# A change to a kernel

A Trainium2 kernel in raw Bass. Each change is traced through the code before it is run; then its result is given, and at the end why.

## The inputs

From the reference program:

~~~python
kernel_name = 'mk_flamingo_gated_d2_seqx_r8_421dc9'
~~~

The reference program's inputs, by name, type and shape:

~~~text
x: float32 [4, 256, 256]
ctx_1024: float32 [4, 256, 128]
mask_BxS2_bf1: bool [4, 256]
g_xattn: float32 [2]
g_ffn: float32 [2]
L0_xattn_in_proj_w: float32 [256, 128]
L0_xattn_conv_w: float32 [256, 1, 4]
L0_xattn_conv_b: float32 [256]
L0_xattn_x_proj_w: float32 [40, 256]
L0_xattn_dt_proj_w: float32 [256, 8]
L0_xattn_dt_proj_b: float32 [256]
L0_xattn_A_log: float32 [256, 16]
L0_xattn_D: float32 [256]
L0_ffn_gate_w: float32 [64, 256]
L0_ffn_wg: float32 [64, 256, 96]
L0_ffn_wu: float32 [64, 256, 96]
L0_ffn_wd: float32 [64, 96, 256]
L1_xattn_Wq: float32 [256, 2048]
L1_xattn_Wk: float32 [128, 1024]
L1_xattn_Wv: float32 [128, 1024]
L1_xattn_Wo: float32 [2048, 256]
L1_ffn_w1: float32 [1024, 256]
L1_ffn_b1: float32 [1024]
L1_ffn_ln_g: float32 [1024]
L1_ffn_ln_b: float32 [1024]
L1_ffn_w2: float32 [256, 1024]
L1_ffn_b2: float32 [256]
~~~

## The kernel

This version passes the check below. Parts that the changes do not touch are left out, as marked.

~~~python
from contextlib import ExitStack
import concourse.bass as bass
from concourse import mybir
ALU = mybir.AluOpType
ACT = mybir.ActivationFunctionType
AX = mybir.AxisListType
F32 = mybir.dt.float32
F32R = mybir.dt.float32r
BF16 = mybir.dt.bfloat16
I32 = mybir.dt.int32
U32 = mybir.dt.uint32
U8 = mybir.dt.uint8
P = 128
class Chain:
    def __init__(self, engine, sem):
        self.engine, self.sem, self.base, self.n = engine, sem, 0, 0
# ... lines 17 to 19 left out
    def wait(self, back=0):
# ... lines 21 to 24 left out
B, L, H, DM = 4, 256, 256, 128
NT = B * L // P
NS, NCONV, DTR = 16, 4, 8
DT = H // P
E, K, CAP, I = 64, 8, 64, 96
# ... lines 30 to 35 left out
GROUP = 4
RING = 4
NG = E // GROUP
# ... lines 39 to 41 left out
def build_program(nc, t, out):
    with ExitStack() as ctx:
# ... lines 44 to 48 left out
        ps = ctx.enter_context(nc.psum_tensor("ps", [P, 8, 512], F32))
# ... lines 50 to 55 left out
        through = sb("through", [P, P], BF16)
# ... lines 57 to 70 left out
        idx_x = sb("idx_x", [P, NG * 2], I32)
# ... lines 72 to 86 left out
        share = ebuf[:, 6 * H:8 * H].rearrange("p (c e) -> p c e", c=NT)
# ... lines 88 to 130 left out
        mqk, nvo, folded = [], [], []
        for pair, name in ((mqk, "mqk"), (nvo, "nvo")):
# ... lines 133 to 136 left out
        mqk = [m[:].rearrange("p n (a b) -> p n a b", a=2) for m in mqk]
        with ExitStack() as high_scope:
            eo_hi = sb("eo_hi", [P, 2, 2, H], F32R, high_scope)
        w1T = sb("w1T", [P, 2, FI], BF16)
        with ExitStack() as low_scope:
            eo_lo = sb("eo_lo", [P, 2, 2, H], F32R, low_scope)
# ... lines 143 to 148 left out
        results = [xn[:, 4:6, :], xn[:, 6:8, :], pexp[:].rearrange("p (q n) e -> p q (n e)", q=2)]
# ... lines 150 to 171 left out
        slot_tok = spent[:, 1536:1536 + NG * 2]
        slot_share = spent[:, 1568:1568 + 2 * RING].rearrange("p (s q) -> p s q", s=RING)
# ... lines 174 to 182 left out
        def gate_up_slot(g):
            if g == NG - 1:
# ... lines 185 to 192 left out
        G = sb("G", [P, 2, K, H])
# ... lines 194 to 201 left out
        qT = [sb(f"qT{k}", [P, 2, L], F32R) for k in range(2)]
# ... lines 203 to 220 left out
        xnT3 = [sb(f"xnT3_{k}", [P, 2, 2, L], F32R) for k in range(2)]
# ... lines 222 to 270 left out
        d_eo = [sem(f"d_eo{k}") for k in range(3)]
# ... lines 272 to 274 left out
        wabs_ready, summed, wtern_ready = sem("wabs_ready"), sem("summed"), sem("wtern_ready")
        wternT_in_psum, wternT_ready, mask_ready = sem("wternT_in_psum"), sem("wternT_ready"), sem("mask_ready")
        xeT_in_psum, xeT_ready, gu_done = sem("xeT_in_psum"), sem("xeT_ready"), sem("gu_done")
        sg_ready, hg_ready, turned_h = sem("sg_ready"), sem("hg_ready"), sem("turned_h")
        hT_ready, down_done, eo_ready = sem("hT_ready"), sem("down_done"), sem("eo_ready")
        d_gath = [[sem(f"d_gath{cc}{half}") for half in range(2)] for cc in range(2)]
        eo_hi_ready, eo_lo_ready = sem("eo_hi_ready"), sem("eo_lo_ready")
        combined, ve3_ready, rstd3_ready = sem("combined"), sem("ve3_ready"), sem("rstd3_ready")
        xn3_ready, xnT3_in_psum, xnT3_hi, xnT3_ready = (sem("xn3_ready"), sem("xnT3_in_psum"), sem("xnT3_hi"),
                                                        sem("xnT3_ready"))
        c_hi, c_ready, rows_ready = sem("c_hi"), sem("c_ready"), sem("rows_ready")
        q_done, q_hi, q_ready = sem("q_done"), sem("q_hi"), sem("q_ready")
        s_done, s_masked, p_exp, p_inv, p_ready = (sem("s_done"), sem("s_masked"), sem("p_exp"), sem("p_inv"),
                                                   sem("p_ready"))
        pT_in_psum, pT_ready = sem("pT_in_psum"), sem("pT_ready")
        av_done, o_hi, o_ready, o_added = sem("av_done"), sem("o_hi"), sem("o_ready"), sem("o_added")
        x3_ready = sem("x3_ready")
        f_var = [sem("f_var0"), sem("f_var1")]
        f_root = [sem("f_root0"), sem("f_root1")]
        f_q, f_qT_in_psum, f_qT, f_h_done = sem("f_q"), sem("f_qT_in_psum"), sem("f_qT"), sem("f_h_done")
        f_h, f_silu, f_hn, f_scaled = sem("f_h"), sem("f_silu"), sem("f_hn"), sem("f_scaled")
        f_act = sem("f_act")
        f_hq, f_hqT_in_psum, f_hqT, f_y, f_out = (sem("f_hq"), sem("f_hqT_in_psum"), sem("f_hqT"), sem("f_y"),
                                                  sem("f_out"))
        f_mean = sem("f_mean")
        f_front, f_back = sem("f_front"), sem("f_back")
        f_gated, f_rest, f_last = sem("f_gated"), sem("f_rest"), sem("f_last")
        comb_steps, ln_steps = sem("comb_steps"), sem("ln_steps")
        def feeds(slot):
            return [(f, slot - NH * (f + 1)) for f in range(B - 1) if 0 <= slot - NH * (f + 1) <= 27]
        block = ctx.enter_context(nc.Block())
        def wait_count(engine, s, n):
            if not isinstance(n, int) or n > 0:
# ... lines 308 to 313 stand in the diff
        def _(sp_):
            dma = sp_.dma_start
            dma(ctx_tm[:], t["ctx_1024"].rearrange("b (c p) d -> p (b c) d", p=P)).then_inc(d_ctx, 16)
            with nc.allow_non_contiguous_dma(reason="a few hundred values"):
                dma(win[:], t["L0_xattn_in_proj_w"].rearrange("(t p) d -> p t d", p=P)).then_inc(d_win, 16)
                dma(convw[:], t["L0_xattn_conv_w"].rearrange("(t p) a k -> p t (a k)", p=P)).then_inc(d_win, 16)
                dma(xpw[:], t["L0_xattn_x_proj_w"]).then_inc(d_small, 16)
                dma(dtw[:], t["L0_xattn_dt_proj_w"].rearrange("(t p) r -> p t r", p=P)).then_inc(d_small, 16)
                dma(gw_nat[:], t["L0_ffn_gate_w"]).then_inc(d_small, 16)
                dma(convb[:], t["L0_xattn_conv_b"].rearrange("(t p) -> p t", p=P)).then_inc(d_small, 16)
                dma(dtb[:], t["L0_xattn_dt_proj_b"].rearrange("(t p) -> p t", p=P)).then_inc(d_small, 16)
                dma(dskip[:], t["L0_xattn_D"].rearrange("(t p) -> p t", p=P)).then_inc(d_small, 16)
                dma(alog[:], t["L0_xattn_A_log"].rearrange("(t p) n -> p t n", p=P)).then_inc(d_small, 16)
                dma(gates[:, 0:2], t["g_xattn"].partition_broadcast(P)).then_inc(d_small, 16)
                dma(gates[:, 2:4], t["g_ffn"].partition_broadcast(P)).then_inc(d_small, 16)
            dma(x[:], t["x"].rearrange("b (c p) h -> p (b c) h", p=P)).then_inc(d_x, 16)
            dma(mk8[:].rearrange("p b l -> p (b l)"),
                t["mask"].rearrange("b l -> (b l)").partition_broadcast(P)).then_inc(d_mask, 16)
            sp_.wait_ge(zeros_ready, 1)
            dma(xrows[B * L:B * L + 1], zeros[:]).then_inc(d_zero, 16)
            dma(eout[SLOTS:SLOTS + 1], zeros[:, 0:H]).then_inc(d_zero, 16)
            def gate_up_load(g):
                slot = gate_up_slot(g)
                if g == RING:
                    sp_.wait_ge(wqT_in_psum, NKV)
                elif RING < g < NG - 1:
                    sp_.wait_ge(gu_done, g - RING + (g > 2 * RING))
# ... lines 341 to 344 left out
            def down_load(g):
                slot = g % RING if g < NG - 1 else RING
                if RING <= g < NG - 1:
                    sp_.wait_ge(down_done, g - RING + 1)
                dma(down_weights(slot)[0:I], t["L0_ffn_wd"][g * GROUP:g * GROUP + GROUP].rearrange("e i h -> i e h"))\
                    .then_inc(d_w[slot] if g < RING else down_landed[slot][0] if slot < RING else d_ffn, 16)
            for g in range(RING):
                gate_up_load(g)
                down_load(g)
            sp_.wait_ge(d_zero, 32)
            sp_.wait_ge(dt_ready, 2)
            sp_.wait_ge(dtlow_ready, 3)
            sp_.wait_ge(mask_ready, 1)
            dma(wk, t["L1_xattn_Wk"]).then_inc(d_kv, 16)
            dma(wvv, t["L1_xattn_Wv"]).then_inc(d_kv, 16)
            for j in range(2):
                dma(wq[:, :, j, :], t["L1_xattn_Wq"][P * j:P * j + P, :].rearrange("p (g n) -> p g n", g=NKV))\
                    .then_inc(d_qo, 16)
            dma(wo[:], t["L1_xattn_Wo"].rearrange("(h p) n -> p h n", p=P)).then_inc(d_qo, 16)
            gate_up_load(NG - 1)
            down_load(NG - 1)
            for hb in range(2):
                sp_.wait_ge(xn_ready, 4 * hb + 4)
                dma(xrows[512 * hb:512 * hb + 512, 0:H].rearrange("(c p) h -> p c h", p=P),
                    xn[:, 4 * hb:4 * hb + 4, :]).then_inc(d_rows, 16)
                sp_.wait_ge(chosen_ready, 2 * hb + 2)
                dma(xrows[512 * hb:512 * hb + 512, H:].rearrange("(c p) e -> p c e", p=P),
                    share[:, 4 * hb:4 * hb + 4, :]).then_inc(d_rows, 16)
            sp_.wait_ge(mn_done, NKV)
            sp_.wait_ge(d_ffn, 48)
# ... lines 375 to 381 stand in the diff
            for g in range(NG + 2):
                if g < RING:
                    gate_up_load(g + RING + 1)
                elif RING < g < NG - 1 - RING:
                    gate_up_load(g + RING)
                if 0 <= g - 2 < NG - 1 - RING:
                    down_load(g - 2 + RING)
                if g > 1:
                    put(g - 2)
            sp_.wait_ge(down_done, NG)
            sp_.wait_ge(combined, 2)
            for dst, name in ((b1v, "L1_ffn_b1"), (lng, "L1_ffn_ln_g"), (lnb, "L1_ffn_ln_b"), (b2v, "L1_ffn_b2")):
                dma(dst, t[name].partition_broadcast(P)).then_inc(d_kv, 16)
            out_rows = out.rearrange("b (c p) h -> b p c h", p=P)
            for b in range(B):
                if b + 1 < B:
                    sp_.wait_ge(f_out, b + 1)
                    dma(out_rows[b], yb).then_inc(d_out, 16)
            for k in range(2):
                sp_.wait_ge(f_out, B + k)
                dma(out_rows[B - 1][:, k], yb[:, k]).then_inc(d_out, 16)
            sp_.wait_ge(d_out, 16 * B + 16)
            for k in range(3):
                sp_.wait_ge(d_eo[k], 16 * ((NG + 2 - k) // 3))
            sp_.wait_ge(d_zero, 32)
        @block.gpsimd
        def _(pool):
# ... lines 409 to 444 left out
            def normal_rows(c):
                pool.wait_ge(rstd_ready, 2)
                nc.gpsimd.tensor_scalar(xn[:, c, :], x[:, c, :], mv[:, c, 0:1], rstd[:, c:c + 1],
                                        ALU.subtract, ALU.mult).then_inc(xn_ready, 1)
# ... lines 449 to 476 left out
            def take_rows(g):
                if g >= RING:
                    pool.wait_ge(hg_ready, g - RING + 1)
# ... lines 480 to 490 left out
            for g in range(RING, NG):
                take_rows(g)
            def gather(b, cc, k):
                if cc == 0 and k == 0:
# ... lines 495 to 497 left out
                col = K * (2 * b + cc) + k
                nc.gpsimd.indirect_dma_start(
                    G[:, cc, k, :], None, eout,
                    bass.IndirectOffsetOnAxis(ap=idx_g[:, col:col + 1], axis=0),
                    bounds_check=SLOTS, oob_is_err=False).then_inc(d_gath[cc][2 * k // K], 16)
# ... lines 503 to 536 left out
            for k in range(3):
                pool.wait_ge(d_eo[k], 16 * ((NG + 2 - k) // 3))
# ... lines 539 to 585 left out
        def _(act):
# ... lines 587 to 589 left out
            for k in range(2):
                act.wait_ge(ctxT_in_psum, k + 1)
                A(ctxT[:, 2 * k:2 * k + 2, PAD:], bank(k).rearrange("p (b l) -> p b l", b=2), ACT.Copy)\
                    .then_inc(ctxT_ready, 1)
            act.wait_ge(winT_in_psum, 1)
            A(winT[:, 1, 0, :], bank(4)[:, 0:P], ACT.Copy).then_inc(winT_ready, 1)
            act.wait_ge(winT_in_psum, 2)
            A(winT[:, 0], bank(5).rearrange("p (k e) -> p k e", k=NCONV), ACT.Copy).then_inc(winT_ready, 1)
            act.wait_ge(d_small, 144)
            def gate_rows(hb):
                for c in range(4 * hb, 4 * hb + 4):
                    A(sz[:, c, :], x[:, c, :], ACT.Silu, scale=rstd[:, c:c + 1], bias=nmr[:, c:c + 1])
# ... lines 602 to 612 left out
            for rows in (slice(64, 128), slice(0, 32)):
                A(split[rows, :], xdbl[rows, :], ACT.Copy).then_inc(split_high, 1)
            A(tg[:], gates[:], ACT.Tanh).then_inc(tg_ready, 1)
            A(amat[:], alog[:], ACT.Exp).then_inc(tg_ready, 1)
            for d in range(DT):
# ... lines 618 to 620 left out
                A(sp[2 * d + 1][:], sp[2 * d][:], ACT.Exp, scale=-1.0).then_inc(sp_exp, 1)
# ... lines 622 to 627 left out
            def decay(hb, m, j):
# ... lines 629 to 632 left out
                A(bank(d).rearrange("p (b l) -> p b l", b=2)[:, :, 1:],
                  dtv[:, d, 512 * hb:512 * hb + 512].rearrange("p (b l) -> p b l", b=2)[:, :, 1:],
                  ACT.Exp, scale=amat[:, d, bass.ds(2 * m + j // 2, 1)]).then_inc(da_ready, 1)
            def copy_b(hb, m, k):
                act.wait_ge(b_spread, 16 * hb + 2 * m + k + 1)
                wait_count(act, pool_dbu, 32 * hb + 2 * (2 * m + k) - 2)
                A(brow[:, k, :], bank(4), ACT.Copy).then_inc(b_copied, 1)
# ... lines 640 to 644 left out
            def rows_turned(hb, k):
                act.wait_ge(xnT_in_psum, 2 * hb + k + 1)
                A(dtv[:, k, 512 * hb:512 * hb + 512], bank(6 + k if hb else 5), ACT.Copy).then_inc(xnT_ready, 1)
# ... lines 648 to 650 left out
            def take_folded(n):
                g, k = n % NKV, 1 - n // NKV
                act.wait_ge(mn_done, n + 1)
                A((mqk, nvo)[k][0][:, 2 * g:2 * g + 2].rearrange("p a b c -> p (a b c)" if k == 0 else "p a b -> p (a b)"),
                  bank((n + 2) % 4), ACT.Copy)
                A(folded[k][:, 2 * g:2 * g + 2].rearrange("p a b -> p (a b)"), bank((n + 2) % 4), ACT.Copy)\
# ... lines 657 to 674 left out
            for n, k in enumerate((2, 3, 0, 1)):
                act.wait_ge(kvT_in_psum, n + 1)
                dst = (wkT, wvT)[k // 2]
                A(dst[:, 4 * (k % 2):4 * (k % 2) + 4, :].rearrange("p a b -> p (a b)"), bank(k), ACT.Copy)\
# ... lines 679 to 687 left out
            def turned_wq(g):
# ... lines 689 to 691 left out
                A(wqT[:, g % 2].rearrange("p a b -> p (a b)"), bank(6 + g % 2), ACT.Copy).then_inc(wqT_ready, 1)
            turned_wq(0)
            for g in range(NKV):
                if g + 1 < NKV:
                    turned_wq(g + 1)
                if g == 1:
                    act.wait_ge(idx_in_psum, 1)
                    act.wait_ge(cum_read, 2)
                    A(pos, counts, ACT.Copy).then_inc(pos_ready, 1)
                if g == 5:
                    act.wait_ge(idx_in_psum, 2)
                take_folded(NKV + g)
            def turn(g):
                act.wait_ge(xeT_in_psum, g + 1)
                wait_count(act, gu_done, g - 1)
                A(xeT[:, g % 2].rearrange("p q k c -> p (q k c)"), bank(g % 2), ACT.Copy).then_inc(xeT_ready, 1)
            def gate(g):
                act.wait_ge(gu_done, g + 1)
                wait_count(act, hg_ready, g - 1)
                A(sg[:, g % 2], bank(2 + g % 2)[:, 0:4 * I].rearrange("p (q i) -> p q i", q=2)[:, :, 0:I], ACT.Silu)\
                    .then_inc(sg_ready, 1)
            def turned_rows(g):
                act.wait_ge(turned_h, g + 1)
                wait_count(act, down_done, g - 1)
                A(hT[:, g % 2, :], ps[0:I, 6, 0:2 * P], ACT.Copy).then_inc(hT_ready, 1)
            def take_out(g):
                act.wait_ge(down_done, g + 1)
                act.wait_ge(hg_ready, g + 1)
                wait_count(act, d_eo[g % 3], 16 * (g // 3))
                wait_count(act, eo_lo_ready, g - 1)
                for q in range(2):
                    last = A(results[g % 3][:, q, :], ps[:, 4 + g % 2, H * q:H * q + H], ACT.Copy,
                             scale=slot_share[:, g % RING, q:q + 1])
                last.then_inc(eo_ready, 1)
# ... lines 726 to 731 stand in the diff
            for g in range(NG):
                if g + 2 < NG:
                    turn(g + 2)
                if g + 1 < NG:
                    gate(g + 1)
# ... lines 737 to 743 stand in the diff
                dst = w1T[:, k, :] if k < 2 else w2T[:, 4 * k - 8:4 * k - 4, :].rearrange("p a b -> p (a b)")
                A(dst, bank((k + 1) % 4).bitcast(BF16), ACT.Copy).then_inc(wternT_ready, 1)
            def context_high(b):
                wait_count(act, s_done, NH * (b - 1))
                A(cT[0][:, b % 2], ctxT[:, b, PAD:], ACT.Copy).then_inc(c_hi, 1)
            def context_rows(b):
# ... lines 750 to 762 stand in the diff
                wait_count(act, p_ready, i - 1)
                for tt in range(2):
                    last = A(pr[:, h % 2, tt, :], sneg[:, h % 2, tt, :], ACT.Exp, scale=-1.0,
                             bias=smin[:, h % 2, tt:tt + 1], accum_out=psum_[:, h % 2, tt:tt + 1])
                last.then_inc(p_exp, 1)
            def turned_p(b, h):
                i = NH * b + h
                act.wait_ge(pT_in_psum, i + 1)
                wait_count(act, av_done, i - 1)
                A(pT[:, h % 2].rearrange("p a b -> p (a b)"), bank(4), ACT.Copy).then_inc(pT_ready, 1)
            def o_high(b, h):
                i = NH * b + h
                act.wait_ge(av_done, i + 1)
                wait_count(act, o_added, i - 1)
                A(oT[0][:, h % 2], bank(3 + 2 * (h % 2))[:, 0:L], ACT.Copy).then_inc(o_hi, 1)
            def preload(at, function):
                A(spare_act[:, at:at + 1], mhalf[:, 0:1], function)
            def turned(f):
                act.wait_ge(f_qT_in_psum, f + 1)
                A(xqT, bank(2).bitcast(BF16)[:, 0:2 * H], ACT.Copy).then_inc(f_qT, 1)
            def silu(f, k):
                act.wait_ge(f_h, 2 * f + k + 1)
                wait_count(act, f_act, 6 * f)
                A(tanhs[k], hbuf[:, k, :], ACT.Tanh, scale=0.5).then_inc(f_silu, 1)
            def gelu(f, k):
                act.wait_ge(f_gated, 2 * f + k + 1)
                A(hbuf[:, k, :], hbuf[:, k, :], ACT.Gelu, scale=0.5, accum_out=fsum[:, k:k + 1]).then_inc(f_act, 1)
# ... lines 790 to 798 left out
            def turned_hidden(f, k):
                act.wait_ge(f_hqT_in_psum, 2 * f + k + 1)
                A(hqT[:, FI * k:FI * k + FI], bank(7 - 5 * k).bitcast(BF16), ACT.Copy).then_inc(f_hqT, 1)
            def tail_turned(k):
                act.wait_ge(f_qT_in_psum, B + k)
                A(xqT[:, H * k:H * k + H], bank(k).bitcast(BF16)[:, 0:H], ACT.Copy).then_inc(f_qT, 1)
            def tail_tanh(k, n):
                act.wait_ge(f_h, 2 * B - 2 + 2 * k + n + 1)
                act.wait_ge(f_act, 6 * B - 6)
                A(tanhs[k][:, 512 * n:512 * n + 512], hbuf[:, k, 512 * n:512 * n + 512], ACT.Tanh, scale=0.5)\
                    .then_inc(f_silu, 1)
            def tail_gelu(k, n):
                act.wait_ge(f_gated, 2 * B - 2 + 2 * k + n + 1)
                part = hbuf[:, k, 512 * n:512 * n + 512]
                A(part, part, ACT.Gelu, scale=0.5, accum_out=fhalf[:, k, n:n + 1]).then_inc(f_act, 1)
            def tail_deviation(k):
                act.wait_ge(f_mean, B + k)
                act.wait_ge(f_act, 6 * B - 6 + 3 * k + 2)
                A(squared, hbuf[:, k, :], ACT.Square, bias=fmean[:, k:k + 1], accum_out=fdev[:, k:k + 1])\
                    .then_inc(f_act, 1)
            def tail_squares(k):
                act.wait_ge(f_hn, 2 * B - 2 + k + 1)
                act.wait_ge(f_act, 6 * B + k)
                A(squared, hbuf[:, k, :], ACT.Square, accum_out=fsq[:, k:k + 1]).then_inc(f_act, 1)
            def tail_rounded(n):
                act.wait_ge(f_scaled, 2 * B - 2 + n + 1)
                A(hq[:, 512 * n:512 * n + 512], hbuf[:, 0, 512 * n:512 * n + 512], ACT.Copy, bias=-MAGIC)\
                    .then_inc(f_hq, 1)
            def tail_turned_hidden(n):
                act.wait_ge(f_hqT_in_psum, 2 * B - 2 + n + 1)
# ... lines 829 to 837 stand in the diff
                if 3 <= slot < NH * B + 3:
                    turned_p((slot - 3) // NH, (slot - 3) % NH)
                if b + 1 < B:
                    if h == 13:
                        context_high(b + 1)
                for f, at in feeds(slot):
                    if at == 9 and f < B - 2:
                        turned(f)
                    if at == (12 if f < B - 2 else 10):
                        silu(f, 1)
                    if at == 12 and f == B - 2:
                        gelu(f, 0)
                        gelu(f, 1)
                    if at == 18 and f < B - 2:
                        squares(f, 1)
                    if at == 22 and f < B - 2:
                        turned_hidden(f, 0)
                    if at == (22 if f < B - 2 else 20):
                        turned_hidden(f, 1)
                if 4 <= slot < NH * B + 4:
                    o_high((slot - 4) // NH, (slot - 4) % NH)
                if slot + 2 < NH * B:
                    q_high((slot + 2) // NH, (slot + 2) % NH)
                for f, at in feeds(slot):
                    if at == 8 and f == B - 2:
# ... lines 863 to 875 left out
                if b + 1 < B:
                    if h == 13:
                        norm_high(b + 1)
                    if h == 14:
                        context_rows(b + 1)
# ... lines 881 to 911 left out
        def _(pe):
# ... lines 913 to 1139 left out
            def gate_up(g):
# ... lines 1141 to 1146 left out
                wait_count(pe, hg_ready, g - 1)
# ... lines 1148 to 1150 left out
                            last = pe.matmul(ps[CAP * e:CAP * e + CAP, 2 + g % 2, 2 * I * q:2 * I * q + 2 * I]
                                             .rearrange("p (w i) -> p w i", w=2),
                                             xeT[:, g % 2, q, k, CAP * e:CAP * e + CAP],
                                             gate_up_weights(slot)[:, :, 2 * q + e, I * k:I * k + I],
                                             start=(k == 0), stop=(k == 1))
                last.then_inc(gu_done, 1)
            def turn_h(g):
                pe.wait_ge(hg_ready, g + 1)
                wait_count(pe, hT_ready, g)
                for q in range(2):
                    last = pe.transpose(ps[0:I, 6, P * q:P * q + P], hg[:, g % 2, q, :], ident[:])
                last.then_inc(turned_h, 1)
            def down(g):
                slot = g % RING if g < NG - 1 else RING
                if RING <= g < NG - 1:
                    pe.wait_ge(down_landed[slot][0], down_landed[slot][1] + 16 * (g // RING))
                pe.wait_ge(hT_ready, g + 1)
                wait_count(pe, eo_ready, g - 1)
                for q in range(2):
                    for e in range(2):
                        last = pe.matmul(ps[CAP * e:CAP * e + CAP, 4 + g % 2, H * q:H * q + H],
                                         hT[:, g % 2, P * q + CAP * e:P * q + CAP * e + CAP],
                                         down_weights(slot)[0:I, 2 * q + e, :], start=True, stop=True)
                last.then_inc(down_done, 1)
            pe.wait_ge(mn_copied, 2 * NKV)
# ... lines 1176 to 1181 stand in the diff
                                             (eo_hi, eo_lo)[n][:, g % 2, q, :], start=(g + q + tt + n == 0),
                                             stop=(g == NG - 1 and q + tt + n == 3))
                last.then_inc(summed, 1)
            def turn_ternary(k):
                if k % 2 == 0:
                    pe.wait_ge(wtern_ready, k // 2 + 1)
                src = wtern[k // 2]
                for j in range(8):
                    if k < 2:
                        part, at = src[:, H * j + P * k:H * j + P * k + P], P * j
                    else:
                        part = src[:, FI * (j % 2) + P * (4 * (k - 2) + j // 2):][:, 0:P]
                        at = H * (j // 2) + P * (j % 2)
                    last = pe.transpose(bank((k + 1) % 4).bitcast(BF16)[:, at:at + P], part, identb[:])
                last.then_inc(wternT_in_psum, 1)
            pe.wait_ge(idx_x_ready, 2)
            turn_rows(0)
            gate_up(0)
            for g in range(NG + 3):
                if g + 1 < NG:
                    turn_rows(g + 1)
                if 0 < g < NG:
                    gate_up(g)
                if g == 0:
                    pe.wait_ge(wabs_ready, 1)
                    pe.matmul(ps[:, 7, 0:2], ones[:], wabs[:], start=True, stop=True).then_inc(summed, 1)
                if 1 <= g < NG + 1:
# ... lines 1209 to 1220 stand in the diff
                return pe.matmul(o, lhs[1], rhs[0], start=False, stop=stop)
# ... lines 1222 to 1244 stand in the diff
                i = NH * b + h
                pe.wait_ge(q_ready, i + 1)
                if h == 0:
                    pe.wait_ge(c_ready, b + 1)
                wait_count(pe, s_masked, i)
                for tt in range(2):
                    last = mm3(ps[:, 1, L * tt:L * tt + L],
                               [q[:, h % 2, P * tt:P * tt + P] for q in qT], [v[:, b % 2] for v in cT], True, True)
                last.then_inc(s_done, 1)
            def turn_p(b, h):
                i = NH * b + h
                pe.wait_ge(p_ready, i + 1)
                wait_count(pe, pT_ready, i)
                for st in range(2):
                    for tt in range(2):
                        last = pe.transpose(ps[:, 4, L * st + P * tt:L * st + P * tt + P],
                                            pn[:, h % 2, tt, P * st:P * st + P], ident[:])
                last.then_inc(pT_in_psum, 1)
            def values(b, h):
                i = NH * b + h
                pe.wait_ge(pT_ready, i + 1)
                if h == 0:
                    pe.wait_ge(rows_ready, b + 1)
                wait_count(pe, o_ready, i - 1)
                for st in range(2):
# ... lines 1270 to 1272 left out
            def project(b, h):
# ... lines 1274 to 1277 left out
                for tt in range(2):
                    last = mm3(ps[:, 6, H * tt:H * tt + H], [v[:, h % 2, P * tt:P * tt + P] for v in oT],
# ... lines 1280 to 1315 left out
            def tail_turn_in(k):
                pe.wait_ge(f_q, B + k)
                pe.wait_ge((q_ready, s_masked)[k], NH * B)
# ... lines 1319 to 1399 left out
        def _(dve):
# ... lines 1401 to 1410 left out
            def taps(hb, between):
                dve.wait_ge(conv_done, hb + 1)
                found = bank(2 + hb).rearrange("p (b l) -> p b l", b=2)
                total = du[:, 1, 512 * hb:512 * hb + 512].rearrange("p (b l) -> p b l", b=2)
                chain.link(V.tensor_scalar(total, found, convw[:, 1, PAD:PAD + 1], None, ALU.mult))
                between()
                for k in range(PAD - 1, 0, -1):
                    back = PAD - k
                    chain.link(V.scalar_tensor_tensor(total[:, :, back:], found[:, :, 0:L - back], convw[:, 1, k:k + 1],
                                                      total[:, :, back:], ALU.mult, ALU.add))
                V.scalar_tensor_tensor(total[:, :, PAD:], found[:, :, 0:L - PAD], convw[:, 1, 0:1],
# ... lines 1422 to 1457 left out
            chain.link(V.tensor_tensor(rest[64:128, :], xdbl[64:128, :], split[64:128, :], ALU.subtract))
            chain.link(V.tensor_copy(split[64:128, :], rest[64:128, :]))
            chain.link(V.tensor_tensor(rest[96:128, :], rest[96:128, :], split[96:128, :], ALU.subtract))
# ... lines 1461 to 1466 left out
            for d in range(DT):
                dve.wait_ge(sp_u, d + 1)
                chain.step(V.scalar_tensor_tensor(sp[2 * d + 1][:], sp[2 * d][:], -1.0, sp[2 * d + 1][:],
                                                  ALU.add, ALU.subtract))
            chain.wait()
            for d in range(DT):
                dve.wait_ge(sp_ln, d + 1)
                chain.link(V.tensor_tensor(dtv[:, d], dtv[:, d], sp[2 * d + 1][:], ALU.subtract))
# ... lines 1475 to 1524 left out
            def lower_logits(hb):
# ... lines 1526 to 1528 left out
                V.tensor_tensor(lsub[:], logits, nmax[:].unsqueeze(2).to_broadcast([P, 4, E]), ALU.subtract)\
# ... lines 1530 to 1540 left out
            def shares(hb):
# ... lines 1542 to 1544 left out
                V.tensor_tensor(share[:, half, :], pexp[:, half, :], wtop[:].unsqueeze(2).to_broadcast([P, 4, E]),
                                ALU.mult).then_inc(chosen_ready, 1)
            def cum_out(hb):
# ... lines 1548 to 1551 left out
                chain.link(V.tensor_scalar(eights, whole, 3.5, 8 * MAGIC, ALU.subtract, ALU.add))
                V.tensor_scalar(counts[:, half, :], whole, CAP + 2.0, None, ALU.min)
                V.scalar_tensor_tensor(below[:, half, :], eights, 8 * MAGIC, whole, ALU.subtract, ALU.subtract)\
# ... lines 1555 to 1565 left out
            def picks_of_slots():
# ... lines 1567 to 1573 left out
                chain.step(V.tensor_tensor(last_pick.rearrange("p (e b) -> p e b", e=2),
                                           each[:, :, 7:8].to_broadcast([P, 2, 8]), each, ALU.subtract))
# ... lines 1576 to 1633 left out
            for c in range(4, NT):
                V.tensor_scalar(xn[:, c, :], x[:, c, :], mv[:, c, 0:1], rstd[:, c:c + 1],
                                ALU.subtract, ALU.mult).then_inc(xn_ready, 1)
# ... lines 1637 to 1673 left out
            def weight_scales():
                dve.wait_ge(summed, 1)
                chain.link(V.tensor_scalar(wmean[:], ps[:, 7, 0:2], 1.0 / (H * FI), 1e-5, ALU.mult, ALU.max))
                chain.link(V.reciprocal(wscale[:], wmean[:]))
            def ternary(k, step):
# ... lines 1679 to 1682 left out
                if step == 1:
                    chain.step(V.tensor_scalar(flat, flat, MAGIC, 1.0, ALU.subtract, ALU.min))
                if step == 2:
                    V.tensor_scalar(wtern[k], flat, -1.0, None, ALU.max).then_inc(wtern_ready, 1)
            def folded_low(k):
                dve.wait_ge(mn_copied, 2 * NKV)
                span = slice(NH // 2 * (k % 2), NH // 2 * (k % 2) + NH // 2)
                high, low = (d[:, span].rearrange("p a b c -> p (a b c)" if k < 2 else "p a b -> p (a b)")
                             for d in (mqk, nvo)[k // 2])
                full = folded[k // 2][:, span].rearrange("p a b -> p (a b)")
                V.tensor_tensor(low, full, high.bitcast(F32), ALU.subtract).then_inc(mn_low, 1)
            def gated(g):
                dve.wait_ge(sg_ready, g + 1)
                wait_count(dve, turned_h, g - 1)
                up = bank(2 + g % 2)[:, 0:4 * I].rearrange("p (q i) -> p q i", q=2)[:, :, I:2 * I]
                V.tensor_tensor(hg[:, g % 2], sg[:, g % 2], up, ALU.mult).then_inc(hg_ready, 1)
            def slot_shares(g):
                dve.wait_ge(d_xe[g % RING], 32 * (g // RING + 1))
                for e in range(2):
                    rows = slice(CAP * e, CAP * e + CAP)
                    at = 2 * ROW * (g % RING) + H + GROUP * g + e
                    chain.step(V.tensor_copy(slot_share[rows, g % RING, :], xe_flat[rows, at:at + ROW + 3:ROW + 2]))
            def placed(g):
                wait_count(dve, summed, g)
                dve.wait_ge(idx_x_ready, 2)
                for q in range(2):
# ... lines 1709 to 1714 stand in the diff
                    .then_inc(eo_lo_ready, 1)
            weight_sums()
            dve.wait_ge(d_rows, 64)
            dve.wait_ge(consts_ready, 6)
            for g in range(2):
                slot_shares(g)
                gated(g)
            for g in range(NG):
                if g + 2 < NG:
                    slot_shares(g + 2)
                if g > 0:
                    low_out(g - 1)
                if g + 2 < NG:
                    gated(g + 2)
                if g == 0:
                    weight_scales()
                    choice_ids()
                if g == 1:
                    choice_slots()
                if 2 <= g < NT:
                    slots_of(g)
                if g == NT:
                    choice_indices()
                if 7 < g < 11:
                    for n in (2 * g - 16, 2 * g - 15):
                        ternary(n // 3, n % 3)
                if 2 < g < 5:
                    folded_low(g - 3)
# ... lines 1743 to 1749 stand in the diff
                at = 8 * (b - 1) + 4 * cc
                wide, into, plus = ((2, 0, 4), (2, 2, 6), (2, 0, 2), (1, 0, 1))[k]
                for half in range(2):
                    if k < 2:
                        dve.wait_ge(d_gath[cc][half], 8 * K * b)
                if k > 1:
                    dve.wait_ge(comb_steps, at + k)
                V.tensor_tensor(G[:, cc, into:into + wide, :], G[:, cc, into:into + wide, :],
                                G[:, cc, plus:plus + wide, :], ALU.add).then_inc(comb_steps, 1)
            def add_experts(b, cc):
                c = 2 * b + cc
                if b == 0:
                    dve.wait_ge(summed, NG + 1)
                    found = ps[:, 7, H * cc:H * cc + H]
                else:
                    dve.wait_ge(comb_steps, 8 * (b - 1) + 4 * cc + 4)
                    found = G[:, cc, 0, :]
                V.scalar_tensor_tensor(x[:, c, :], found, tg[:, 2:3], x[:, c, :], ALU.mult, ALU.add)\
                    .then_inc(combined, 1)
                dve.wait_ge(combined, c + 1)
                V.bn_stats(stats[:, cc, :], x[:, c, :]).then_inc(ln_steps, 1)
                dve.wait_ge(ln_steps, 2 * c + 1)
                hold(1)
                V.bn_aggr(mv[:, cc, :], stats[:, cc, :]).then_inc(ln_steps, 1)
                if cc == 1:
                    dve.wait_ge(ln_steps, 4 * b + 4)
                    V.tensor_scalar(ve3[:], mv[:, 0:2, 1], EPS, None, ALU.add)\
                        .then_inc(ve3_ready, 1)
            def norm3(b):
                dve.wait_ge(rstd3_ready, b + 1)
# ... lines 1780 to 1786 stand in the diff
                last.then_inc(xn3_ready, 1)
            def low(dst, src, hi, s):
                V.tensor_tensor(dst, src, hi.bitcast(F32), ALU.subtract).then_inc(s, 1)
            def context_low(b):
# ... lines 1791 to 1797 stand in the diff
            def q_low(b, h):
# ... lines 1799 to 1805 stand in the diff
                wait_count(dve, p_exp, i - 1)
                hold(0)
                for tt in range(2):
                    last = V.tensor_tensor_reduce(sneg[:, h % 2, tt, :], ps[:, 1, L * tt:L * tt + L], mbias[:, b, :],
                                                  -(DH ** -0.5), 3e38, ALU.add, ALU.min,
                                                  accum_out=smin[:, h % 2, tt:tt + 1])
                last.then_inc(s_masked, 1)
            def inverse(b, h):
                i = NH * b + h
                dve.wait_ge(p_exp, i + 1)
                wait_count(dve, p_ready, i - 1)
                V.reciprocal(pinv[:, h % 2, :], psum_[:, h % 2, :]).then_inc(p_inv, 1)
            def o_low(b, h):
                i = NH * b + h
                dve.wait_ge(o_hi, i + 1)
                wait_count(dve, o_added, i - 1)
                low(oT[1][:, h % 2], bank(3 + 2 * (h % 2))[:, 0:L], oT[0][:, h % 2], o_ready)
            def add_attention(b):
                dve.wait_ge(o_added, NH * b + NH)
                pair = x[:, 2 * b:2 * b + 2, :].rearrange("p a h -> p (a h)")
                V.scalar_tensor_tensor(pair, bank(6), tg[:, 1:2], pair, ALU.mult, ALU.add).then_inc(x3_ready, 1)
            def tail_add(k):
                dve.wait_ge(o_added, NH * B)
                row = x[:, 2 * B - 2 + k, :]
                V.scalar_tensor_tensor(row, ps[:, 6, H * k:H * k + H], tg[:, 1:2], row, ALU.mult, ALU.add)\
# ... lines 1831 to 1869 left out
            def front_norm(f):
                step, sync = steps_of(f_front, 13, f, 4)
                for k in range(2):
                    step(V.tensor_scalar(xf[:, k, :], x[:, 2 * f + k, :], mv[:, 2 + k, 0:1], None, ALU.subtract))
                sync()
                step(V.tensor_reduce(famax[:, 0, :], xf, AX.X, ALU.max, apply_absolute_value=True))
            def front_round(f):
# ... lines 1877 to 1884 left out
                V.tensor_scalar(xq, xf.rearrange("p a h -> p (a h)"), MAGIC, None, ALU.subtract).then_inc(f_q, 1)
# ... lines 1886 to 1925 left out
            def scale_round(f, k):
# ... lines 1927 to 1930 left out
                V.tensor_scalar(hq[:, FI * k:FI * k + FI], hbuf[:, k, :], MAGIC, None, ALU.subtract)\
# ... lines 1932 to 1969 left out
            def tail_norm(k):
                step, sync = tail_steps(0)
                step(V.tensor_scalar(xf[:, k, :], x[:, 2 * B - 2 + k, :], mv[:, 2 + k, 0:1], None, ALU.subtract))
# ... lines 1973 to 1975 left out
            def tail_round(k):
# ... lines 1977 to 1983 left out
                V.tensor_scalar(xq[:, H * k:H * k + H], xf[:, k, :], MAGIC, None, ALU.subtract).then_inc(f_q, 1)
# ... lines 1985 to 2036 left out
            def tail_whole(n):
                dve.wait_ge(f_scaled, 2 * B + n + 1)
                V.tensor_scalar(hq[:, FI + 512 * n:FI + 512 * n + 512], hbuf[:, 1, 512 * n:512 * n + 512], MAGIC, None,
                                ALU.subtract).then_inc(f_last, 1)
# ... lines 2041 to 2056 left out
            for cc in range(2):
                add_experts(0, cc)
# ... lines 2059 to 2207 left out
def kernel(**inputs):
# ... lines 2209 to 2223 left out
    return r.results[0]["out_0"]
~~~

## The check

Each version is built for the chip and then run in the instruction-level simulator with its race detector on. The run must end, and the outputs must be finite and agree with the reference within bounds. A version can fail by a data race, a semaphore race, a deadlock, NaN or inf, wrong values, a read of memory that it has not written, or a refusal by the build. The simulator fills memory that was never written with NaN and refuses most reads of bytes that still belong to an earlier tile. The race detector takes semaphore waits and drains, with what follows from them, as order. Queue order serves between TensorE's matmuls and transposes, except in the row-tile case below; on another engine it does not order a compute instruction's write after an earlier compute instruction's read, whatever the distance. It also counts as data races, when nothing orders them, two engines on one PSUM bank and 32-partition quadrant, reads included; two matmuls from different row tiles of one tiling mode into one bank and quadrant; and two Pool instructions in which different Q7 cores both read or both write the same 16 partitions, the cores being counted from each operand's start partition. A wait on an engine's compute instruction covers its earlier compute instructions. Most reads of SBUF or PSUM bytes last written under another tensor's name are refused, padding included.

## Change 1, to the kernel above

~~~diff
--- before.py
+++ after.py
@@ -308,6 +308,10 @@
                 engine.wait_ge(s, n)
         def bank(k):
             return ps[:, k, :]
+        def norm_out(b, j):
+            return ps[:, 2 + j, 0:L] if b == 0 else ps[:, 2, L * j:L * j + L]
+        def query_out(i):
+            return ps[:, 5 if i == 1 else 0, 0:L]
         def cols(ap, a, b):
             return ap[:, a:b]
         @block.sync
@@ -375,7 +379,7 @@
             dma(w1, t["L1_ffn_w1"].rearrange("(c p) h -> p c h", p=P)).then_inc(d_ffn, 16)
             dma(w2, t["L1_ffn_w2"].rearrange("(c p) n -> p c n", p=P)).then_inc(d_ffn, 16)
             def put(g):
-                sp_.wait_ge(eo_ready, g + 1)
+                sp_.wait_ge(eo_ready, g + 1 if g < NG - 1 else NG + 1)
                 dma(eout[2 * P * g:2 * P * g + 2 * P].rearrange("(q p) h -> p q h", p=P), results[g % 3])\
                     .then_inc(d_eo[g % 3], 16)
             gate_up_load(RING)
@@ -726,6 +730,17 @@
                 act.wait_ge(eo_ready, g + 1)
                 wait_count(act, summed, g)
                 A(eo_hi[:, g % 2], results[g % 3], ACT.Copy).then_inc(eo_hi_ready, 1)
+            def take_out_last():
+                g = NG - 1
+                act.wait_ge(down_done, NG)
+                act.wait_ge(hg_ready, NG)
+                act.wait_ge(d_eo[g % 3], 16 * (g // 3))
+                act.wait_ge(eo_lo_ready, g - 1)
+                act.wait_ge(summed, g)
+                for q in range(2):
+                    found, share = ps[:, 4 + g % 2, H * q:H * q + H], slot_share[:, g % RING, q:q + 1]
+                    A(results[g % 3][:, q, :], found, ACT.Copy, scale=share).then_inc(eo_ready, 1)
+                    A(eo_hi[:, g % 2, q, :], found, ACT.Copy, scale=share).then_inc(eo_hi_ready, 1)
             turn(0)
             turn(1)
             gate(0)
@@ -737,7 +752,7 @@
                 turned_rows(g)
                 if g > 0:
                     take_out(g - 1)
-            take_out(NG - 1)
+            take_out_last()
             for k in (0, 2, 1, 3):
                 act.wait_ge(summed, NG + k % 2)
                 act.wait_ge(wternT_in_psum, k + 1)
@@ -750,13 +765,18 @@
                 wait_count(act, av_done, NH * (b - 1))
                 A(cS[:, b % 2], ctx_tm[:, 2 * b:2 * b + 2, :], ACT.Copy, scale=alive[:, b:b + 1]).then_inc(rows_ready, 1)
             def norm_high(b):
-                act.wait_ge(xnT3_in_psum, b + 1)
+                if b == 0:
+                    for j in range(2):
+                        act.wait_ge(xnT3_in_psum, j + 1)
+                        A(xnT3[0][:, 0, j, :], norm_out(0, j), ACT.Copy).then_inc(xnT3_hi, 1)
+                    return
+                act.wait_ge(xnT3_in_psum, b + 2)
                 A(xnT3[0][:, b % 2].rearrange("p a b -> p (a b)"), bank(2), ACT.Copy).then_inc(xnT3_hi, 1)
             def q_high(b, h):
                 i = NH * b + h
                 act.wait_ge(q_done, i + 1)
                 wait_count(act, s_done, i - 1)
-                A(qT[0][:, h % 2], bank(0)[:, 0:L], ACT.Copy).then_inc(q_hi, 1)
+                A(qT[0][:, h % 2], query_out(i), ACT.Copy).then_inc(q_hi, 1)
             def exps(b, h):
                 i = NH * b + h
                 act.wait_ge(s_masked, i + 1)
@@ -829,9 +849,9 @@
                 A(hqT[:, 512 * n:512 * n + 512], bank(5 - 3 * n).bitcast(BF16)[:, 0:512], ACT.Copy).then_inc(f_hqT, 1)
             preload(0, ACT.Exp)
             context_high(0)
-            context_rows(0)
             norm_high(0)
             q_high(0, 0)
+            context_rows(0)
             q_high(0, 1)
             for slot in range(NH * B + 5):
                 b, h = divmod(slot, NH)
@@ -1176,6 +1196,8 @@
             def combine(g):
                 pe.wait_ge(eo_lo_ready, g + 1)
                 for q in range(2):
+                    if g == NG - 1 and q == 1:
+                        pe.wait_ge(eo_lo_ready, NG + 1)
                     for tt in range(2):
                         for n in range(2):
                             last = pe.matmul(ps[:, 7, H * tt:H * tt + H], place[:, g % 2, q, P * tt:P * tt + P],
@@ -1209,12 +1231,13 @@
                     turn_h(g - 1)
                 if g > NG:
                     turn_ternary(g - NG - 1)
+                if g == NG + 2:
+                    turn_ternary(2)
                 if 1 < g < NG + 2:
                     down(g - 2)
                 if g > 2:
                     combine(g - 3)
-            for k in range(2, 4):
-                turn_ternary(k)
+            turn_ternary(3)
             def mm3(o, lhs, rhs, start, stop):
                 pe.matmul(o, lhs[0], rhs[0], start=start, stop=False)
                 pe.matmul(o, lhs[0], rhs[1], start=False, stop=False)
@@ -1222,23 +1245,27 @@
             def turn_xn3(b):
                 pe.wait_ge(xn3_ready, b + 1)
                 if b == 0:
-                    pe.wait_ge(wternT_ready, 4)
+                    pe.wait_ge(wternT_ready, 3)
                 elif b > 1:
                     pe.wait_ge(f_h, 2 * (b - 1))
                 for j in range(2):
                     for cc in range(2):
-                        last = pe.transpose(ps[:, 2, L * j + P * cc:L * j + P * cc + P],
+                        last = pe.transpose(norm_out(b, j)[:, P * cc:P * cc + P],
                                             xn[:, cc, P * j:P * j + P], ident[:])
-                last.then_inc(xnT3_in_psum, 1)
+                    if b == 0 or j == 1:
+                        last.then_inc(xnT3_in_psum, 1)
             def queries(b, h):
                 i = NH * b + h
-                if h == 0:
-                    pe.wait_ge(xnT3_ready, b + 1)
+                if h == 0 and b > 0:
+                    pe.wait_ge(xnT3_ready, b + 2)
                 if b == 0 and h == 0:
                     pe.wait_ge(mn_low, 4)
-                wait_count(pe, q_ready, i)
+                    pe.wait_ge(wternT_ready, 4)
+                wait_count(pe, q_ready, (0, 0, 1)[i] if i < 3 else i)
                 for j in range(2):
-                    last = mm3(ps[:, 0, 0:L], [m[:, h, j, :] for m in mqk],
+                    if i == 0:
+                        pe.wait_ge(xnT3_ready, j + 1)
+                    last = mm3(query_out(i), [m[:, h, j, :] for m in mqk],
                                [v[:, b % 2, j, :] for v in xnT3], j == 0, j == 1)
                 last.then_inc(q_done, 1)
             def scores(b, h):
@@ -1709,6 +1736,12 @@
                     col = 2 * g + q
                     chain.step(V.tensor_scalar(place[:, g % 2, q, :], iota_tok, slot_tok[:, col:col + 1], None,
                                                ALU.is_equal))
+            def low_out_last(q):
+                g = NG - 1
+                dve.wait_ge(eo_ready, NG + q)
+                dve.wait_ge(eo_hi_ready, NG + q)
+                V.tensor_tensor(eo_lo[:, g % 2, q, :], results[g % 3][:, q, :], eo_hi[:, g % 2, q, :].bitcast(F32),
+                                ALU.subtract).then_inc(eo_lo_ready, 1)
             def low_out(g):
                 dve.wait_ge(eo_hi_ready, g + 1)
                 V.tensor_tensor(eo_lo[:, g % 2], results[g % 3], eo_hi[:, g % 2].bitcast(F32), ALU.subtract)\
@@ -1743,7 +1776,8 @@
                 if 10 < g < 13:
                     folded_low(g - 9)
                 placed(g)
-            low_out(NG - 1)
+            for q in range(2):
+                low_out_last(q)
             def hold(at):
                 V.memset(spare[:, at:at + 1], 0.0)
             def add_choices(b, cc, k):
@@ -1780,7 +1814,7 @@
                 if b == 0:
                     dve.wait_ge(d_rows, 64)
                 else:
-                    dve.wait_ge(xnT3_in_psum, b)
+                    dve.wait_ge(xnT3_in_psum, b + 1)
                 for cc in range(2):
                     last = V.tensor_scalar(xn[:, cc, :], x[:, 2 * b + cc, :], mv[:, cc, 0:1], rstd3[:, cc:cc + 1],
                                            ALU.subtract, ALU.mult)
@@ -1791,7 +1825,12 @@
                 dve.wait_ge(c_hi, b + 1)
                 low(cT[1][:, b % 2], ctxT[:, b, PAD:], cT[0][:, b % 2], c_ready)
             def norm_low(b):
-                dve.wait_ge(xnT3_hi, b + 1)
+                if b == 0:
+                    for j in range(2):
+                        dve.wait_ge(xnT3_hi, j + 1)
+                        low(xnT3[1][:, 0, j, :], norm_out(0, j), xnT3[0][:, 0, j, :], xnT3_ready)
+                    return
+                dve.wait_ge(xnT3_hi, b + 2)
                 low(xnT3[1][:, b % 2].rearrange("p a b -> p (a b)"), bank(2),
                     xnT3[0][:, b % 2].rearrange("p a b -> p (a b)"),
                     xnT3_ready)
@@ -1799,7 +1838,7 @@
                 i = NH * b + h
                 dve.wait_ge(q_hi, i + 1)
                 wait_count(dve, s_done, i - 1)
-                low(qT[1][:, h % 2], bank(0)[:, 0:L], qT[0][:, h % 2], q_ready)
+                low(qT[1][:, h % 2], query_out(i), qT[0][:, h % 2], q_ready)
             def masked(b, h):
                 i = NH * b + h
                 dve.wait_ge(s_done, i + 1)
~~~

### Trace

1. The hunks, in order.
   - New helpers: `norm_out` (banks 2 and 3 for b=0, bank 2 otherwise) and `query_out` (bank 5 for i=1, otherwise bank 0).
   - `put(15)` waits for `eo_ready` 17.
   - `take_out_last` splits group 15 by q, and `eo_hi` is taken from PSUM directly.
   - `norm_high` splits b=0 by j, later thresholds become b+2, and `q_high` reads `query_out`.
   - `context_rows(0)` moves behind `q_high(0, 0)`.
   - `combine(15)` takes a second wait, and `turn_ternary(2)` moves into g=18, ahead of `combine(15)`.
   - `turn_xn3` waits for `wternT_ready` 3 when b=0.
   - `queries` waits per j for i=0 and gets new `q_ready` thresholds.
   - DVE gains `low_out_last`, and `norm3`, `norm_low` and `q_low` follow.

2. Counts of the expert tail, NG=16. Groups 0 to 14 give `eo_ready` 15, `eo_hi_ready` 15 and `eo_lo_ready` 15; the last group adds two to each, ending at 17. `low_out_last(0)` waits for 16 and 16, `low_out_last(1)` for 17 and 17. `combine(15)` waits for 16, then 17. `put(14)` waits for 15 and `put(15)` for 17. `down(15)` needs only `eo_ready` 14. All of these are reachable and each semaphore has one incrementing engine.

3. Are the buffers of group 15 free when `take_out_last` writes them? `results[0]` last held group 12: `d_eo[0]` at 80 is five puts (0, 3, 6, 9, 12), and `eo_lo_ready` 14 covers `low_out(12)`. `eo_hi[:, 1]` last held group 13: `eo_lo_ready` 14 covers DVE's read, and `summed` 15 is the weight-sum matmul plus combines 0 to 13. `eo_lo[:, 1]` is written after `eo_hi_ready` 16, which sits behind that same `summed` wait. The five waits of `take_out` and the `summed` wait of its hi copy all survive with g=15.

4. The removed `act.wait_ge(eo_ready, g + 1)` guarded ACT's read of `results` after its own write. Does the new hi copy need it? It reads `found` in bank 5 and `share`, so `results` is no longer its source. DVE, which subtracts, waits for both writes. `slot_share` slot 3 was written before `gated(15)`, and `hg_ready` 16 covers it. ACT reading PSUM into an SBUF tensor with a [P,1] scale has the same form as the neighbouring copy. The value is found times share, and the low part is the residue of what was actually rounded, so the numbers agree.

5. The local name `share` in `take_out_last` hides the outer `share` only in that function. The q=0 and q=1 rows of `results[0]` are `xn[:, 4]` and `xn[:, 5]`, so DVE's read of q=0 beside ACT's write of q=1 touches different bytes.

6. Does moving `turn_ternary(2)` early hit bank 3 or deadlock? It writes bank (2+1)%4=3. Its previous use is `gate_up(15)`, read by ACT's silu and then DVE's `gated(15)`; PE passed `hg_ready` 16 in `turn_h(15)` at g=16. It waits for `wtern_ready` 2, given by DVE at g=10. PE at g=18 then runs k=1, k=2, `combine(15)`, then k=3. ACT copies k=0, 2, 1, 3 with `summed` 16, 16, 17, 17; `take_out_last` comes before that loop, so `combine(15)` gets its operands without any of these copies.

7. Does the k=2 copy now overwrite something `combine(15)` still reads? By sizes, `w1T` may reuse the room of `eo_hi` after its scope ends, with 2048-byte halves matching the two slots; the `w2T` declaration is left out. Under that layout k=0 and k=2 fall on slot 0, last read by `combine(14)`, and `summed` 16 covers that. k=1 and k=3 fall on slot 1 and keep `summed` 17. The thresholds are unchanged, so the early transpose cannot release a destination sooner than they allow.

8. `turn_xn3(0)` waits for `wternT_ready` 3. By ACT's order the first three copies are k=0, 2, 1, which emptied banks 1, 3 and 2. The transposes go to banks 2 and 3 exactly. Bank 0 (k=3) may still be under ACT's read, but PE first writes it in `queries(0,0)`, which now has `pe.wait_ge(wternT_ready, 4)`.

9. Bank conflicts in the split norm. The j=0 transpose ends with count 1; ACT reads bank 2 while PE writes bank 3. `xnT3_hi` 1 lets DVE read bank 2 while ACT reads bank 3. The Trainium skill's PSUM page says different banks may be used at once. `queries(0,0)` waits for `xnT3_ready` 1 before its j=0 matmuls and 2 before j=1; its accumulation in bank 0 stays open across that wait, but no printed matmul enters bank 0 between.

10. Running counts for later b: b=0 leaves `xnT3_in_psum`, `xnT3_hi` and `xnT3_ready` at 2; b=1 brings 3. `norm_high(1)`, `norm_low(1)` and `queries(1,0)` wait for 3. `norm3(1)` waits for `xnT3_in_psum` 2, that is, after both reads of `xn` by `turn_xn3(0)`; `norm3(3)` waits for 4. These match. `turn_xn3(1)` rewrites bank 2 without a wait of its own; PE had already taken `xnT3_ready` 2 in `queries(0,0)`.

11. Is bank 5 free for `queries(0,1)`? `down(15)` wrote it and `take_out_last` read it; `wternT_ready` 4 comes later on ACT, so the wait in `queries(0,0)` covers those reads. With i=1 no `q_ready` is needed. i=2 returns to bank 0 and waits for `q_ready` 1, which follows ACT's and DVE's reads of i=0. i=3 waits for 3, i=63 for 63. ACT reading bank 5 beside DVE on bank 0 is harmless.

12. The next writer of bank 5 is `values(0,1)`, for o in bank 3+2·1. It needs `pT_ready` 2, which descends from `scores(0,1)` and its `q_ready` 2, so both query readers are finished. Bank 3 goes to `values(0,0)`, descending from `q_ready` 1 and so from `xnT3_ready` 2.

13. Moving `context_rows(0)`: `rows_ready` 1 is needed only by `values(0,0)`. `q_high(0,0)` in front of it needs `q_done` 1, which depends on norm and fold data, not on `rows_ready`. No cycle arises.

14. PE's outer slot loop and parts of DVE's are left out; a further reader of the renumbered semaphores there cannot be excluded, and none is printed.

15. Weighing: no fault was found in the printed lines. The riskiest new access is `queries(0,1)` writing bank 5, closed by `pe.wait_ge(wternT_ready, 4)`; next is the first query in bank 0, closed by the same line. The forecast is that the version passes.

Verdict before the run: it passes the check (chance of passing: 88 in 100).

### Result

The version passed the check. It also gave the right result on a Trainium2 chip.

## Why change 1 passed

A near version failed with a data race:

~~~text
PsumBankConflict: PSUM bank conflict (core 0): Activation READ(ps) and the earlier PE WRITE(ps) both use PSUM bank 2, partitions 0-31, and nothing orders them: the earlier instruction is PE instruction #827 and engine Activation is only synchronized with PE instructions through #825.
Prior Instruction I-3706 :  PE Matmult out=[dt.float32@ps_set+1408:[[4096, 128], [1, 128]]] in=[dt.float32@ident_set:[[128, 128], [1, 128]], dt.float32@xn_set+384:[[2048, 128], [1, 128]]] start_tensor_calc=True stop_tensor_calc=True is_transpose=True tile_size=(128, 128) tile_position=(0, 0)  update:S[xnT3_in_psum]++1
[cut]
~~~

From that version to this one:

~~~diff
--- before.py
+++ after.py
@@ -309,4 +309,6 @@
         def bank(k):
             return ps[:, k, :]
+        def norm_out(b, j):
+            return ps[:, 2 + j, 0:L] if b == 0 else ps[:, 2, L * j:L * j + L]
         def query_out(i):
             return ps[:, 5 if i == 1 else 0, 0:L]
@@ -767,5 +769,5 @@
                     for j in range(2):
                         act.wait_ge(xnT3_in_psum, j + 1)
-                        A(xnT3[0][:, 0, j, :], ps[:, 2, L * j:L * j + L], ACT.Copy).then_inc(xnT3_hi, 1)
+                        A(xnT3[0][:, 0, j, :], norm_out(0, j), ACT.Copy).then_inc(xnT3_hi, 1)
                     return
                 act.wait_ge(xnT3_in_psum, b + 2)
@@ -1249,5 +1251,5 @@
                 for j in range(2):
                     for cc in range(2):
-                        last = pe.transpose(ps[:, 2, L * j + P * cc:L * j + P * cc + P],
+                        last = pe.transpose(norm_out(b, j)[:, P * cc:P * cc + P],
                                             xn[:, cc, P * j:P * j + P], ident[:])
                     if b == 0 or j == 1:
@@ -1827,5 +1829,5 @@
                     for j in range(2):
                         dve.wait_ge(xnT3_hi, j + 1)
-                        low(xnT3[1][:, 0, j, :], ps[:, 2, L * j:L * j + L], xnT3[0][:, 0, j, :], xnT3_ready)
+                        low(xnT3[1][:, 0, j, :], norm_out(0, j), xnT3[0][:, 0, j, :], xnT3_ready)
                     return
                 dve.wait_ge(xnT3_hi, b + 2)
~~~

The easiest place to break is the split first norm. `norm_high(0)` starts after `xnT3_in_psum` 1, while PE goes straight on to the j=1 transposes. In this version `norm_out(0, j)` is `ps[:, 2 + j, 0:L]`, so ACT reads bank 2 while PE writes bank 3. DVE's j=0 read of bank 2 likewise runs beside ACT's j=1 read of bank 3.

The near version kept both halves in bank 2. The message's write begins at `ps_set+1408`: 1024 + 256 + 128, so bank 2, j=1, cc=1, the last of four transposes. It is PE #827. ACT was synchronized through #825, likely the j=0, cc=1 transpose that raises the count to 1. Different columns did not help, because the rule goes by bank and 32-partition quadrant. The message, the stated check and the Trainium skill's PSUM page agree on that. A DVE read against an ACT read in that bank was likely a second conflict there; not run.

The move needs bank 3 empty. `pe.wait_ge(wternT_ready, 3)` covers ACT's copies k=0, 2, 1, from banks 1, 3 and 2. Bank 0 is held until `pe.wait_ge(wternT_ready, 4)` in `queries(0, 0)`, which also covers bank 5 for i=1, since `take_out_last` precedes those copies on ACT.

The trace in hindsight. Step 9 decided it: "ACT reads bank 2 while PE writes bank 3" is exactly what the near version lacked, and step 8 showed bank 3 empty.

Step 10 is false in "rewrites bank 2 without a wait of its own": `turn_xn3(1)` waits for `xn3_ready` 2. That count comes from DVE's `norm3(1)`, whose place after `norm_low(0)` is left out, so the print does not show whether it covers bank 2's readers; the `xnT3_ready` 2 that the step names does cover them. Step 3 is false in "The five waits of `take_out`" that survive: four stand before its writes and survive, while the fifth, on `eo_ready`, is the one that step 4 finds removed. The other counts hold on recount.

Step 7 leaned on a left-out `w2T` declaration, and step 12 took the bank of `values` from `o_high`, since its matmul lines are left out. Step 14's doubt about left-out readers of the renumbered semaphores is settled for the simulator run by the pass.

To carry over. When one transfer through PSUM is split so that a reader starts on the first part while TensorE still writes the second, check that the parts lie in different banks or quadrants, not merely different columns, and that the newly used bank's earlier readers are covered by a wait.
